# A change to a kernel

A Trainium2 kernel in Tile for eight cores. Each change is traced through the code before it is run; then its result is given, and at the end why.

## The inputs

From the reference program:

~~~python
kernel_name = 'mk_seq_preln_d1_jaxref_r4_a30834'
~~~

The reference program's inputs, by name, type and shape, before any split over the cores:

~~~text
L0_attn_x: bfloat16 [8, 512, 256]
L0_attn_w_aq: bfloat16 [256, 8, 128]
L0_attn_w_ak: bfloat16 [256, 8, 128]
L0_attn_w_av: bfloat16 [256, 8, 128]
L0_attn_w_ao: bfloat16 [8, 128, 256]
L0_ffn_centroids: bfloat16 [8, 256]
L0_ffn_ln_g: bfloat16 [8, 256]
L0_ffn_ln_b: bfloat16 [8, 256]
L0_ffn_w1: bfloat16 [8, 1024, 256]
L0_ffn_b1: bfloat16 [8, 1024]
L0_ffn_w2: bfloat16 [8, 256, 1024]
L0_ffn_b2: bfloat16 [8, 256]
~~~

## The kernel

This version passes the check below.

~~~python
import numpy as np
import ml_dtypes
import concourse.bass as bass
from concourse import mybir
from concourse.masks import make_identity
from concourse.replica_groups import get_cc_xor_peer_info
A = mybir.AluOpType
AF = mybir.ActivationFunctionType
AX = mybir.AxisListType
BF = mybir.dt.bfloat16
F32 = mybir.dt.float32
U32 = mybir.dt.uint32
I16 = mybir.dt.int16
I32 = mybir.dt.int32
ET = mybir.EngineType
PSUM = bass.MemoryType.PSUM
CORES = ("core_a", "core_b", "hbm")
T, D, H, DH, E, F = 512, 256, 8, 128, 8, 1024
NT = T // 128
CAP = 112
EPS = 1e-5
QK_LIMIT = float((60 * DH) ** 2)
def input_shard_spec():
    return {
        "L0_attn_x": (CORES, None, None),
        "L0_ffn_w1": (CORES, None, None),
        "L0_ffn_w2": (CORES, None, None),
    }
def _rope_tables():
    half = DH // 2
    pos = np.arange(T, dtype=np.float32)
    dims = np.arange(half, dtype=np.float32)
    freqs = np.power(np.float32(10000.0), -dims / np.float32(half)).astype(np.float32)
    ang = freqs[:, None] * pos[None, :]
    cos = np.concatenate([np.cos(ang)] * 2, axis=0)
    sin = np.concatenate([np.sin(ang)] * 2, axis=0)
    return np.stack([cos, sin], axis=1).astype(ml_dtypes.bfloat16)
def kernel(tc, ins, outs):
    nc = tc.nc
    V, S, G, PE = nc.vector, nc.scalar, nc.gpsimd, nc.tensor
    groups = [list(range(8))]
    pid = nc.sync.partition_id()
    rope_dram = nc.inline_tensor(_rope_tables(), name="rope_tables")
    with (
        tc.tile_pool(name="const", bufs=1) as cp,
        tc.tile_pool(name="work", bufs=2) as wp,
        tc.tile_pool(name="psum", bufs=2, space=PSUM) as pp,
    ):
        def big(dtype=F32):
            return pp.tile([128, 2, 512], F32, name="big", tag="big", bufs=2)
        def small_ps(shape, dtype=F32):
            return pp.tile(shape, dtype, name="sm", tag="sm", bufs=4)
        def load(shape, src, name, tag=None, dtype=BF):
            t = cp.tile(shape, dtype, name=name, tag=tag or name)
            nc.sync.dma_start(out=t[:], in_=src)
            return t
        xin = cp.tile([128, NT, D], BF, name="xin")
        xv = ins["L0_attn_x"][0].rearrange("(n p) d -> p n d", p=128)
        for i in range(2):
            nc.sync.dma_start(out=xin[:, 2 * i:2 * i + 2, :], in_=xv[:, 2 * i:2 * i + 2, :])
        w1n = load([128, 8, D], ins["L0_ffn_w1"][0].rearrange("(n p) d -> p n d", p=128), "w1n")
        wq = load([128, 2, H, DH], ins["L0_attn_w_aq"][:, :, :].rearrange("(n p) h d -> p n h d", p=128), "wq")
        wk = load([128, 2, H, DH], ins["L0_attn_w_ak"][:, :, :].rearrange("(n p) h d -> p n h d", p=128), "wk")
        rope = load([128, 2, T], rope_dram[:, :, :], "rope")
        wv = load([128, 2, H, DH], ins["L0_attn_w_av"][:, :, :].rearrange("(n p) h d -> p n h d", p=128), "wv")
        w2n = load([128, 2, F], ins["L0_ffn_w2"][0].rearrange("(n p) f -> p n f", p=128), "w2n")
        WX = D + 16
        rows = cp.tile([8, 3 * D + F], BF, name="rows")
        nc.sync.dma_start(out=rows[:, 0:D], in_=ins["L0_ffn_centroids"][:, :])
        nc.sync.dma_start(out=rows[:, D:2 * D], in_=ins["L0_ffn_ln_g"][:, :])
        nc.sync.dma_start(out=rows[:, 2 * D:3 * D], in_=ins["L0_ffn_ln_b"][:, :])
        nc.sync.dma_start(out=rows[:, 3 * D:3 * D + F], in_=ins["L0_ffn_b1"][:, :])
        wo = cp.tile([128, H, WX], BF, name="wo")
        nc.sync.dma_start(out=wo[:, :, 0:D], in_=ins["L0_attn_w_ao"][:, :, :].rearrange("h d m -> d h m"))
        b2r = load([8, D], ins["L0_ffn_b2"][:, :], "b2r")
        warm = cp.tile([128, 512], BF, name="warm")
        V.memset(warm[:], 0.0)
        ident = cp.tile([128, 128], BF, name="ident")
        make_identity(nc, ident[:])
        ones = cp.tile([128, 128], BF, name="ones")
        V.memset(ones[:], 1.0)
        halves = cp.tile([128, 2], BF, name="halves")
        V.memset(halves[:], 0.0)
        V.memset(halves[0:64, 0:1], 1.0)
        V.memset(halves[64:128, 1:2], 1.0)
        nhalf = cp.tile([128, 4], F32, name="nhalf")
        V.memset(nhalf[:], -0.5)
        eoff = cp.tile([1, E], BF, name="eoff")
        for e in range(E):
            V.memset(eoff[:, e:e + 1], float(e * CAP))
        order = tc.manual_schedule(engines={ET.PE, ET.DVE})
        order.__enter__()
        ps = small_ps([128, 512])
        for i in range(8):
            PE.matmul(ps[:], warm[:, 0:128], warm[:], start=True, stop=True)
        xrT = cp.tile([128, 2, T], BF, name="xrT")
        ps = small_ps([128, 2, T], BF)
        for t in range(NT):
            for d in range(2):
                PE.transpose(ps[:, d, t * 128:(t + 1) * 128], xin[:, t, d * 128:(d + 1) * 128], ident[:])
        S.activation(xrT[:], ps[:], AF.Copy)
        wmine = cp.tile([128, 2, 2048], BF, name="wmine")
        wall = cp.tile([128, 2, E, 2048], BF, name="wall")
        def prep_weights(half):
            for q in range(2):
                ps = small_ps([128, 8, 128], BF)
                for j in range(8):
                    if half == 0:
                        PE.transpose(ps[:, j, :], w1n[:, j, q * 128:(q + 1) * 128], ident[:])
                    else:
                        fb, dh = 4 * q + j // 2, j % 2
                        PE.transpose(ps[:, j, :], w2n[:, dh, fb * 128:(fb + 1) * 128], ident[:])
                dst = wmine[:, half, q * 1024:(q + 1) * 1024].rearrange("p (a b) -> p a b", a=8)
                S.activation(dst, ps[:], AF.Copy)
        xn = cp.tile([128, NT, D], BF, name="xn", tag="t_xn")
        xT = cp.tile([128, 2, T], BF, name="xT")
        wqk = cp.tile([128, 2, 8, 2, 2, 64], BF, name="wqk", tag="wqk")
        psx = small_ps([128, 2, T], BF)
        def split_heads(which, w):
            V.tensor_copy(
                wqk[:, which, :, :, :, :].rearrange("p g c h d -> p g h c d"),
                w[:].rearrange("p m (g h) (c d) -> p (m g) h c d", h=2, c=2),
            )
        if True:
            for i in range(2):
                mv = wp.tile([128, 2, 2], F32, name="mv1", bufs=2)
                for t in range(2):
                    st = wp.tile([128, 6], F32, name="st1", bufs=4)
                    V.bn_stats(st[:], xin[:, 2 * i + t, :])
                    V.bn_aggr(mv[:, t, :], st[:])
                rs = wp.tile([128, 2], F32, name="rs1", bufs=2)
                V.tensor_scalar(rs[:], mv[:, :, 1], EPS, None, A.add)
                G.tensor_tensor(rs[:], rs[:], nhalf[:, 0:2], A.pow)
                if i == 0:
                    mv0, rs0 = mv, rs
            prep_weights(0)
            for i, (mv, rs) in enumerate(((mv0, rs0), (mv, rs))):
                for t in range(2):
                    n = 2 * i + t
                    V.tensor_scalar(xn[:, n, :], xin[:, n, :], mv[:, t, 0:1], rs[:, t:t + 1], A.subtract, A.mult)
                    for d in range(2):
                        PE.transpose(psx[:, d, n * 128:(n + 1) * 128], xn[:, n, d * 128:(d + 1) * 128], ident[:])
            split_heads(0, wq)
            V.tensor_copy(xT[:], psx[:])
            split_heads(1, wk)
        ab = cp.tile([128, 4, 2, 2, T], BF, name="ab", tag="ab")
        raws, sqs, tops = {}, {}, {}
        def project(hp, which):
            ps = big()
            for c in range(2):
                for m in range(2):
                    PE.matmul(
                        ps[:, c, :], wqk[:, which, 4 * m + hp, c, :, :].rearrange("p h d -> p (h d)"), xT[:, m, :],
                        start=(m == 0), stop=(m == 1),
                    )
            raw = wp.tile([128, 2, T], BF, name="raw", bufs=3)
            S.activation(raw[:], ps[:], AF.Copy)
            raws[hp, which] = raw
            sq = wp.tile([128, 2, T], BF, name="sq", bufs=2)
            if hp < 2:
                G.tensor_tensor(sq[:], raw[:], raw[:], A.mult)
            else:
                S.activation(sq[:], ps[:], AF.Square)
            sqs.setdefault(hp, []).append(sq)
        def rotate(hp, which):
            raw = raws[hp, which]
            m1 = wp.tile([128, 2, T], BF, name="m1", bufs=1)
            m2 = wp.tile([128, 2, T], BF, name="m2", bufs=1)
            V.tensor_tensor(m1[:], raw[:], rope[:, 0:1, :].broadcast_to([128, 2, T]), A.mult)
            V.tensor_tensor(m2[:], raw[:], rope[:, 1:2, :].broadcast_to([128, 2, T]), A.mult)
            V.tensor_tensor(ab[:, hp, which, 0, :], m1[:, 0, :], m2[:, 1, :], A.subtract)
            V.tensor_tensor(ab[:, hp, which, 1, :], m1[:, 1, :], m2[:, 0, :], A.add)
        vaug = cp.tile([128, NT, H, DH + 1], BF, name="vaug")
        G.memset(vaug[:, :, :, DH:DH + 1], 1.0)
        def project_v(t):
            ps = big()
            for c in range(2):
                for m in range(2):
                    PE.matmul(
                        ps[:, c, :], xT[:, m, t * 128:(t + 1) * 128], wv[:, m, 4 * c:4 * c + 4, :],
                        start=(m == 0), stop=(m == 1),
                    )
            S.activation(vaug[:, t, :, 0:DH], ps[:].rearrange("p a (b c) -> p (a b) c", b=4), AF.Copy)
        place = {0: (0, 0), 1: (1, 0), 2: (2, 0), 3: (1, 384)}
        onrm = cp.tile([128, NT, H, DH], BF, name="onrm", tag="onrm")
        oT = cp.tile([128, H, T], BF, name="oT")
        pts = {}
        ops = {}
        def scores(hp, n):
            width = (512, 512, 256)[n]
            ps = big()
            for j in (j for j in range(4) if place[j][0] == n):
                o = place[j][1]
                w = (4 - j) * 128
                for c in range(2):
                    for h in range(2):
                        rows_ = slice(h * 64, (h + 1) * 64)
                        PE.matmul(
                            ps[:, h, o:o + w], ab[rows_, hp, 1, c, j * 128:(j + 1) * 128],
                            ab[rows_, hp, 0, c, j * 128:T],
                            start=(c == 0), stop=(c == 1),
                        )
            pt = wp.tile([128, 2, width], BF, name=f"pt{n}")
            S.activation(pt[:], ps[:, :, 0:width], AF.Exp, scale=esc[:, hp:hp + 1])
            for j in (j for j in range(4) if place[j][0] == n):
                o = place[j][1]
                G.affine_select(
                    pt[:, :, o:o + 128], pt[:, :, o:o + 128], [[0, 2], [1, 128]], A.is_ge, 0.0,
                    base=0, channel_multiplier=-1,
                )
            pts[hp, n] = pt
        esc = cp.tile([128, 4], F32, name="esc")
        bps = {}
        def bound(hp, which):
            if which == 0:
                bps[hp] = small_ps([128, 2, NT, 2])
            ps = bps[hp]
            if True:
                for t in range(NT):
                    for c in range(2):
                        PE.matmul(
                            ps[:, which, t, :], sqs[hp][which][:, c, t * 128:(t + 1) * 128], halves[:],
                            start=(c == 0), stop=(c == 1),
                        )
            if which == 0:
                return
            top = wp.tile([128, 2, 2], BF, name="top")
            V.tensor_reduce(top[:], ps[:].rearrange("p w t h -> p w h t"), AX.X, A.max)
            tops[hp] = top
        def bound2(hp):
            pt_ = small_ps([2, 2, 128], BF)
            for which in range(2):
                PE.transpose(pt_[:, which, :], tops[hp][:, which, :], ident[:])
            lim = wp.tile([2, 2], F32, name="lim")
            V.tensor_reduce(lim[:], pt_[:], AX.X, A.max)
            bad = wp.tile([2, 1], BF, name="bad")
            V.tensor_scalar(bad[:], lim[:, 0:1], lim[:, 1:2], QK_LIMIT, A.mult, A.is_gt)
            tops[hp] = bad
        def bound3(hp):
            pc = small_ps([128, 1])
            PE.matmul(pc[:], ones[0:2, :], tops[hp][:], start=True, stop=True)
            V.tensor_scalar(esc[:, hp:hp + 1], pc[:], 0.5, 1.0 / DH, A.is_lt, A.mult)
        def av(hp, i):
            ps = small_ps([128, 2, DH + 1])
            for h in range(2):
                for j in range(i + 1):
                    n, o = place[j]
                    o += (i - j) * 128
                    PE.matmul(
                        ps[:, h, :], pts[hp, n][:, h, o:o + 128], vaug[:, j, 2 * hp + h, :],
                        start=(j == 0), stop=(j == i),
                    )
            ops[hp, i] = ps
        def norm(hp, i):
            ps = ops[hp, i]
            rl = wp.tile([128, 2, 1], F32, name="rl", bufs=4)
            V.reciprocal(rl[:], ps[:, :, DH:DH + 1])
            if True:
                V.tensor_tensor(
                    onrm[:, i, 2 * hp:2 * hp + 2, :], ps[:, :, 0:DH], rl[:].broadcast_to([128, 2, DH]), A.mult
                )
            else:
                for h in range(2):
                    S.activation(onrm[:, i, 2 * hp + h, :], ps[:, h, 0:DH], AF.Copy, scale=rl[:, h, :])
        flips = {}
        def flip(hp, blocks=range(NT)):
            if hp not in flips:
                flips[hp] = small_ps([128, 2, T], BF)
            for h in range(2):
                for i in blocks:
                    PE.transpose(flips[hp][:, h, i * 128:(i + 1) * 128], onrm[:, i, 2 * hp + h, :], ident[:])
            cols = slice(blocks[0] * 128, (blocks[-1] + 1) * 128)
            V.tensor_copy(oT[:, 2 * hp:2 * hp + 2, cols], flips[hp][:, :, cols])
        iota = cp.tile([128, E * CAP], I16, name="iota", tag="w2n")
        G.iota(iota[:], [[1, E * CAP]], base=0, channel_multiplier=0)
        iota8 = cp.tile([128, 1, E], F32, name="iota8")
        G.iota(iota8[:, 0, :], [[1, E]], base=0, channel_multiplier=0, allow_small_or_imprecise_dtypes=True)
        upper = cp.tile([128, 128], BF, name="upper")
        G.affine_select(upper[:], ones[:], [[1, 128]], A.is_gt, 0.0, base=0, channel_multiplier=-1)
        cT = cp.tile([128, 2, 16], BF, name="cT")
        colp = cp.tile([128, 12, 8], F32, name="colp")
        woT = cp.tile([128, 2, H, DH], BF, name="woT", tag="wk")
        chl = wp.tile([8, 2, D], BF, name="chl", bufs=1)
        def centroid_parts():
            cmean = wp.tile([8, 1], F32, name="cmean")
            V.tensor_reduce(cmean[:], rows[:, 0:D], AX.X, A.add)
            V.tensor_scalar(cmean[:], cmean[:], 1.0 / D, None, A.mult)
            cc_ = wp.tile([8, D], F32, name="cc_", bufs=1)
            V.tensor_scalar(cc_[:], rows[:, 0:D], cmean[:], None, A.subtract)
            V.tensor_copy(chl[:, 0, :], cc_[:])
            V.tensor_tensor(chl[:, 1, :], cc_[:], chl[:, 0, :], A.subtract)
        def columns():
            ps = small_ps([128, 16, 8], BF)
            for c in range(4):
                PE.transpose(ps[:, c, :], chl[:, c % 2, (c // 2) * 128:(c // 2 + 1) * 128], ident[0:8, 0:8])
            for c in range(12):
                PE.transpose(ps[:, 4 + c, :], rows[:, D + c * 128:D + (c + 1) * 128], ident[0:8, 0:8])
            V.tensor_copy(cT[:].rearrange("p a (b c) -> p (a b) c", b=2), ps[:, 0:4, :])
            V.tensor_copy(colp[:], ps[:, 4:16, :])
        def flip_wo(m):
            ps = small_ps([128, H, DH], BF)
            for h in range(H):
                PE.transpose(ps[:, h, :], wo[:, h, m * 128:(m + 1) * 128], ident[:])
            V.tensor_copy(woT[:, m, :, :], ps[:])
        def project_centroids():
            ps = small_ps([128, H, 8])
            for h in range(H):
                for k in range(4):
                    m, part = k // 2, k % 2
                    PE.matmul(
                        ps[:, h, :], woT[:, m, h, :], cT[:, m, part * 8:(part + 1) * 8], start=(k == 0), stop=(k == 3)
                    )
            V.tensor_copy(wo[:, :, D:D + 8], ps[:])
            V.tensor_tensor(wo[:, :, D + 8:D + 16], ps[:], wo[:, :, D:D + 8], A.subtract)
        def send_weights():
            with tc.collective(replica_groups=groups, shared_outs=[wall[:]], sems=2) as cc:
                incs = [
                    cc.remote_dma_broadcast_einops(
                        wall[:, half, :, :], wmine[:, half, :], remote_sem=cc.sems[half], repeat="R p f -> S p R f"
                    )
                    for half in range(2)
                ]
                for half in range(2):
                    cc.wait_inc(cc.sems[half], incs[half], acquire=[wall[:, half, :, :]])
        def avn(hp, i):
            av(hp, i)
            norm(hp, i)
        order.__exit__(None, None, None)
        project(0, 0)
        project(0, 1)
        rotate(0, 0)
        project_v(0)
        project_v(1)
        bound(0, 0)
        bound(0, 1)
        rotate(0, 1)
        project(1, 0)
        bound2(0)
        project(1, 1)
        bound3(0)
        project_v(2)
        project_v(3)
        rotate(1, 0)
        bound(1, 0)
        bound(1, 1)
        scores(0, 0)
        prep_weights(1)
        send_weights()
        rotate(1, 1)
        scores(0, 1)
        bound2(1)
        project(2, 0)
        scores(0, 2)
        project(2, 1)
        bound3(1)
        bound(2, 0)
        avn(0, 0)
        avn(0, 1)
        rotate(2, 0)
        scores(1, 0)
        bound(2, 1)
        avn(0, 2)
        avn(0, 3)
        rotate(2, 1)
        scores(1, 1)
        bound2(2)
        project(3, 0)
        scores(1, 2)
        flip(0)
        bound3(2)
        project(3, 1)
        avn(1, 0)
        avn(1, 1)
        bound(3, 0)
        rotate(3, 0)
        scores(2, 0)
        avn(1, 2)
        bound(3, 1)
        avn(1, 3)
        scores(2, 1)
        rotate(3, 1)
        flip_wo(0)
        bound2(3)
        scores(2, 2)
        flip(1)
        centroid_parts()
        bound3(3)
        avn(2, 0)
        avn(2, 1)
        scores(3, 0)
        avn(2, 2)
        flip_wo(1)
        scores(3, 1)
        avn(2, 3)
        columns()
        scores(3, 2)
        flip(2)
        project_centroids()
        zn = cp.tile([128, NT, D], BF, name="zn", tag="t_xn")
        base = cp.tile([128, NT, D], F32, name="base", tag="wq")
        onehot = cp.tile([128, NT, E], BF, name="onehot")
        mx = cp.tile([128, NT, 8], F32, name="mx")
        mi = cp.tile([128, NT, 8], U32, name="mi")
        slot = cp.tile([128, NT, 1], F32, name="slot")
        rs2 = cp.tile([128, NT, 2], F32, name="rs2")
        mvs = cp.tile([128, NT, 2], F32, name="mvs")
        pm = cp.tile([128, NT, E * CAP], BF, name="pm", tag="wqk")
        x2 = [big(), big()]
        def x2_ps(t):
            return x2[t // 2][:, t % 2, :]
        def out_proj(t, heads):
            for h in heads:
                PE.matmul(
                    x2_ps(t)[:, 0:WX], oT[:, h, t * 128:(t + 1) * 128], wo[:, h, :], start=(h == 0), stop=(h == H - 1)
                )
            if heads[0] == 0:
                for m in range(2):
                    PE.matmul(
                        x2_ps(t)[:, D:WX], xrT[:, m, t * 128:(t + 1) * 128], cT[:, m, :], start=False, stop=False,
                    )
                PE.matmul(x2_ps(t)[:, 0:D], ident[:], xin[:, t, :], start=False, stop=False)
        poss = {}
        def choose(t):
            ps = x2_ps(t)
            aff = wp.tile([128, 8], F32, name="aff")
            V.tensor_reduce(aff[:], ps[:, D:WX].rearrange("p (x e) -> p e x", x=2), AX.X, A.add)
            V.max(mx[:, t, :], aff[:])
            V.max_index(mi[:, t, :], mx[:, t, :], aff[:])
            idx = wp.tile([128, 1], F32, name="idx")
            V.tensor_copy(idx[:], mi[:, t, 0:1])
            V.tensor_scalar(onehot[:, t, :], iota8[:, 0, :], idx[:], None, A.is_equal)
            pp_ = small_ps([128, E])
            PE.matmul(pp_[:], ones[0:1, :], eoff[:], start=True, stop=False)
            for u in range(t):
                PE.matmul(pp_[:], ones[:], onehot[:, u, :], start=False, stop=False)
            PE.matmul(pp_[:], upper[:], onehot[:, t, :], start=False, stop=True)
            poss[t] = pp_
        def stats(t):
            ps = x2_ps(t)
            mv = mvs[:, t, :]
            st = wp.tile([128, 6], F32, name="st2", bufs=4)
            V.bn_stats(st[:], ps[:, 0:D])
            V.bn_aggr(mv, st[:])
            r2 = rs2[:, t, :]
            V.tensor_scalar(r2[:, 0:1], mv[:, 1:2], EPS, None, A.add)
            V.tensor_scalar(r2[:, 1:2], mv[:, 1:2], 1.0 + EPS, EPS * EPS, A.mult, A.add)
            G.tensor_tensor(r2, r2, nhalf[:, 0:2], A.pow)
        def place_tokens(t):
            junk = wp.tile([128, E], F32, name="junk")
            V.tensor_tensor(junk[:], poss[t][:], onehot[:, t, :], A.mult)
            V.tensor_reduce(slot[:, t, :], junk[:], AX.X, A.add)
            V.tensor_scalar(pm[:, t, :], iota[:], slot[:, t, :], None, A.is_equal)
        def normalise(t):
            ps = x2_ps(t)
            r2 = rs2[:, t, :]
            nb = wp.tile([128, 2], F32, name="nb", bufs=4)
            V.tensor_scalar(nb[:], r2, mvs[:, t, 0:1], -1.0, A.mult, A.mult)
            S.activation(zn[:, t, :], ps[:, 0:D], AF.Identity, scale=r2[:, 1:2], bias=nb[:, 1:2])
            sc = wp.tile([128, 1], F32, name="sc", bufs=4)
            V.tensor_scalar(sc[:], r2[:, 0:1], 1.0, None, A.add)
            S.activation(base[:, t, :], ps[:, 0:D], AF.Identity, scale=sc[:], bias=nb[:, 0:1])
        HS = 4 * CAP
        def gather(ps, half, d, ts):
            for t in ts:
                PE.matmul(
                    ps[:, 0:HS], zn[:, t, d * 128:(d + 1) * 128], pm[:, t, half * HS:(half + 1) * HS],
                    start=(t == 0), stop=(t == NT - 1),
                )
        first, last = list(range(H - 2)), [H - 2, H - 1]
        avn(3, 0)
        avn(3, 1)
        avn(3, 2)
        avn(3, 3)
        out_proj(0, first)
        flip(3, [0])
        out_proj(1, first)
        flip(3, [1])
        out_proj(0, last)
        flip(3, [2])
        out_proj(2, first)
        out_proj(1, last)
        flip(3, [3])
        out_proj(3, first)
        out_proj(2, last)
        out_proj(3, last)
        for t in range(NT):
            choose(t)
            if t > 0:
                place_tokens(t - 1)
            stats(t)
            if t > 0:
                normalise(t - 1)
        place_tokens(NT - 1)
        normalise(NT - 1)
        gp = [small_ps([128, 512]) for d in range(2)]
        for d in range(2):
            gather(gp[d], 0, d, range(3))
        xs = cp.tile([128, 2, E, CAP], BF, name="xs", tag="w1n")
        def gathered(ps, half, d):
            for e4 in range(4):
                e = half * 4 + e4
                src = ps[:, e4 * CAP:(e4 + 1) * CAP]
                if d == 0:
                    S.activation(
                        xs[:, d, e, :], src, AF.Identity, scale=colp[:, d, e:e + 1], bias=colp[:, 2 + d, e:e + 1]
                    )
                else:
                    V.tensor_scalar(
                        xs[:, d, e, :], src, colp[:, d, e:e + 1], colp[:, 2 + d, e:e + 1], A.mult, A.add
                    )
        for d in range(2):
            gather(gp[d], 0, d, [3])
            gathered(gp[d], 0, d)
        gb = big()
        for d in range(2):
            gather(gb[:, d, :], 1, d, range(NT))
            gathered(gb[:, d, :], 1, d)
        alpha = cp.tile([128, NT, 1], F32, name="alpha")
        def gate():
            V.scalar_tensor_tensor(alpha[:], mx[:, :, 0:1], -1.0, rs2[:, :, 0:1], A.mult, A.mult)
            V.tensor_scalar(alpha[:], alpha[:], 80.0, None, A.min)
            S.activation(alpha[:], alpha[:], AF.Exp)
            V.tensor_scalar(alpha[:], alpha[:], 1.0, None, A.add)
            V.reciprocal(alpha[:], alpha[:])
        gate()
        pc = small_ps([1, E])
        for t in range(NT):
            PE.matmul(pc[:], ones[:, 0:1], onehot[:, t, :], start=(t == 0), stop=(t == NT - 1))
        checks = cp.tile([1, 4], F32, name="checks")
        redo = cp.tile([1, 1], I32, name="redo")
        V.tensor_reduce(checks[:, 0:1], pc[:], AX.X, A.max)
        V.tensor_reduce(checks[:, 1:2], esc[0:1, :], AX.X, A.min)
        V.tensor_scalar(checks[:, 2:3], checks[:, 0:1], CAP + 0.5, None, A.is_gt)
        V.tensor_scalar(checks[:, 3:4], checks[:, 1:2], 0.5 / DH, None, A.is_lt)
        V.tensor_tensor(redo[:], checks[:, 2:3], checks[:, 3:4], A.max)
        again = nc.values_load(
            redo[0:1, 0:1], engines=[ET.PE, ET.DVE, ET.Activation, ET.Pool], min_val=0, max_val=1
        )
        pmT = cp.tile([128, E, T], BF, name="pmT", tag="onrm")
        ohT = cp.tile([8, T], BF, name="ohT")
        def flip_onehot():
            ps = small_ps([8, T], BF)
            for t in range(NT):
                PE.transpose(ps[:, t * 128:(t + 1) * 128], onehot[:, t, :], ident[:])
            V.tensor_copy(ohT[:], ps[:])
        def transpose_pm(e2):
            ps = small_ps([128, 2, T], BF)
            for e_ in range(2):
                e = 2 * e2 + e_
                for t in range(NT):
                    PE.transpose(ps[0:CAP, e_, t * 128:(t + 1) * 128], pm[:, t, e * CAP:(e + 1) * CAP], ident[:])
            V.tensor_copy(pmT[0:CAP, 2 * e2:2 * e2 + 2, :], ps[0:CAP, :, :])
        ysb = cp.tile([128, E, D], BF, name="ysb", tag="wv")
        comb = [small_ps([128, 2, D]) for i in range(2)]
        def cview(t):
            return comb[t // 2][:, t % 2, :]
        def expert(e):
            ps = big()
            hps = ps[:].rearrange("p a (b c) -> p (a b) c", b=4)
            for fb in range(8):
                for d in range(2):
                    PE.matmul(
                        hps[:, fb, 0:CAP], wall[:, 0, e, d * 1024 + fb * 128:d * 1024 + (fb + 1) * 128], xs[:, d, e, :],
                        start=(d == 0), stop=(d == 1),
                    )
            hid = wp.tile([128, 8, CAP], BF, name="hid", tag="pt0")
            for fb in range(8):
                b1c = colp[:, 4 + fb, e:e + 1]
                if fb % 2 == 0:
                    S.activation(hid[:, fb, :], hps[:, fb, 0:CAP], AF.Relu, bias=b1c)
                else:
                    V.tensor_scalar(hid[:, fb, :], hps[:, fb, 0:CAP], b1c, 0.0, A.add, A.max)
            return hid
        def expert2(e, hid):
            ps = small_ps([128, D])
            for fb in range(8):
                PE.matmul(
                    ps[0:CAP, :], hid[:, fb, :], wall[:, 1, e, fb * 256:(fb + 1) * 256], start=(fb == 0), stop=(fb == 7)
                )
            if e % 2 == 0:
                V.tensor_copy(ysb[0:CAP, e, :], ps[0:CAP, :])
            else:
                S.activation(ysb[0:CAP, e, :], ps[0:CAP, :], AF.Copy)
        def combine(e):
            for t in range(NT):
                PE.matmul(
                    cview(t), pmT[0:CAP, e, t * 128:(t + 1) * 128], ysb[0:CAP, e, :],
                    start=False, stop=(e == E - 1 and t % 2 == 1),
                )
        hid = expert(0)
        flip_onehot()
        for t in range(NT):
            PE.matmul(cview(t), ohT[:, t * 128:(t + 1) * 128], b2r[:], start=(t % 2 == 0), stop=False)
        for e in range(E):
            nxt = expert(e + 1) if e + 1 < E else None
            if e < 4:
                transpose_pm(e)
            expert2(e, hid)
            hid = nxt
            if e > 0:
                combine(e - 1)
        combine(E - 1)
        outb = cp.tile([128, NT, D], BF, name="outb", tag="rope")
        for t in range(NT):
            V.scalar_tensor_tensor(outb[:, t, :], cview(t), alpha[:, t, :], base[:, t, :], A.mult, A.add)
        def exact():
            on2 = cp.tile([128, NT, H, DH], BF, name="on2", tag="onrm")
            for h in range(H):
                hp, rows_ = h // 2, slice((h % 2) * 64, (h % 2 + 1) * 64)
                for i in range(NT):
                    w = (i + 1) * 128
                    ps = small_ps([128, T])
                    for c in range(2):
                        PE.matmul(
                            ps[:, 0:w], ab[rows_, hp, 0, c, i * 128:w], ab[rows_, hp, 1, c, 0:w],
                            start=(c == 0), stop=(c == 1),
                        )
                    sc = wp.tile([128, T], F32, name="sc_", tag="m1", bufs=1)
                    V.tensor_copy(sc[:, 0:w], ps[:, 0:w])
                    G.affine_select(
                        sc[:, i * 128:w], sc[:, i * 128:w], [[-1, 128]], A.is_ge, -1e30, base=0, channel_multiplier=1
                    )
                    top = wp.tile([128, 1], F32, name="top2")
                    V.tensor_reduce(top[:], sc[:, 0:w], AX.X, A.max)
                    V.tensor_scalar(top[:], top[:], -1.0 / DH, None, A.mult)
                    pr = wp.tile([128, T], BF, name="pr_", tag="m2", bufs=1)
                    S.activation(pr[:, 0:w], sc[:, 0:w], AF.Exp, scale=1.0 / DH, bias=top[:])
                    pt_ = small_ps([128, NT, 128], BF)
                    for j in range(i + 1):
                        PE.transpose(pt_[:, j, :], pr[:, j * 128:(j + 1) * 128], ident[:])
                    prT = wp.tile([128, NT, 128], BF, name="prT", tag="raw", bufs=3)
                    V.tensor_copy(prT[:, 0:i + 1, :], pt_[:, 0:i + 1, :])
                    po = small_ps([128, DH + 1])
                    for j in range(i + 1):
                        PE.matmul(po[:], prT[:, j, :], vaug[:, j, h, :], start=(j == 0), stop=(j == i))
                    rl = wp.tile([128, 1], F32, name="rl2")
                    V.reciprocal(rl[:], po[:, DH:DH + 1])
                    V.tensor_scalar(on2[:, i, h, :], po[:, 0:DH], rl[:], None, A.mult)
                pt_ = small_ps([128, T], BF)
                for i in range(NT):
                    PE.transpose(pt_[:, i * 128:(i + 1) * 128], on2[:, i, h, :], ident[:])
                V.tensor_copy(oT[:, h, :], pt_[:])
            x2[:] = [big(), big()]
            for t in range(NT):
                out_proj(t, range(H))
                choose(t)
                stats(t)
                normalise(t)
            gate()
            flip_onehot()
            pick = wp.tile([128, NT, E], F32, name="pick")
            V.tensor_copy(pick[:], onehot[:])
            acc = cp.tile([128, NT, D], F32, name="acc", tag="w1n")
            for t in range(NT):
                ps = small_ps([128, D])
                PE.matmul(ps[:], ohT[:, t * 128:(t + 1) * 128], b2r[:], start=True, stop=True)
                V.tensor_copy(acc[:, t, :], ps[:])
            for d in range(2):
                pt_ = small_ps([128, T], BF)
                for t in range(NT):
                    PE.transpose(pt_[:, t * 128:(t + 1) * 128], zn[:, t, d * 128:(d + 1) * 128], ident[:])
                V.tensor_copy(xT[:, d, :], pt_[:])
            for e in range(E):
                xe = wp.tile([128, 2, T], BF, name="xe", tag="raw", bufs=3)
                for d in range(2):
                    V.tensor_scalar(
                        xe[:, d, :], xT[:, d, :], colp[:, d, e:e + 1], colp[:, 2 + d, e:e + 1], A.mult, A.add
                    )
                he = cp.tile([128, 8, T], BF, name="he", tag="wqk")
                for fb in range(8):
                    ps = small_ps([128, T])
                    for d in range(2):
                        PE.matmul(
                            ps[:], wall[:, 0, e, d * 1024 + fb * 128:d * 1024 + (fb + 1) * 128], xe[:, d, :],
                            start=(d == 0), stop=(d == 1),
                        )
                    S.activation(he[:, fb, :], ps[:], AF.Relu, bias=colp[:, 4 + fb, e:e + 1])
                for t in range(NT):
                    ps = small_ps([128, D])
                    for fb in range(8):
                        PE.matmul(
                            ps[:], he[:, fb, t * 128:(t + 1) * 128], wall[:, 1, e, fb * 256:(fb + 1) * 256],
                            start=(fb == 0), stop=(fb == 7),
                        )
                    V.scalar_tensor_tensor(acc[:, t, :], ps[:], pick[:, t, e:e + 1], acc[:, t, :], A.mult, A.add)
            for t in range(NT):
                V.scalar_tensor_tensor(outb[:, t, :], acc[:, t, :], alpha[:, t, :], base[:, t, :], A.mult, A.add)
        every = cp.tile([128, 8, NT, D], BF, name="every")
        with tc.collective(replica_groups=groups, shared_outs=[every[:]], sems=4) as cc:
            with tc.If(again > 0):
                exact()
            for arm in tc.SwitchCoreId([ET.Pool], n=128):
                rank = arm.logical % 8
                home = arm.logical - rank
                if rank > 0:
                    peer = get_cc_xor_peer_info(arm.logical, rank, node_id_4=arm.node_id_4)
                    for t in range(NT):
                        cc.remote_dma(
                            every[:, rank, t, :], outb[:, t, :], remote_sem=cc.sems[t],
                            pid=peer.peer_pid, routing_id=peer.peer_routing_id, dma_engine_mask=peer.peer_dma_mask,
                        )
                else:
                    cc.wait_entry_barrier(synchronizes=[every[:]])
                    for t in range(NT):
                        total = sum(
                            bin(get_cc_xor_peer_info(home + r, r, node_id_4=arm.node_id_4).peer_dma_mask).count("1")
                            for r in range(1, 8)
                        )
                        cc.wait_inc(cc.sems[t], total, acquire=[every[:, :, t, :]])
        ov = outs[0][:, :, :].rearrange("r (n p) d -> p r n d", p=128)
        with tc.If(pid == 0):
            for t in range(NT):
                nc.sync.dma_start(out=ov[:, 0, t, :], in_=outb[:, t, :])
            for t in range(NT):
                nc.sync.dma_start(out=ov[:, 1:8, t, :], in_=every[:, 1:8, t, :])
~~~

## The check

Each version is built for the chip and then run in the instruction-level simulator with its race detector on. The run must end, and the outputs must be finite and agree with the reference within bounds. A version can fail by a data race, a semaphore race, a deadlock, NaN or inf, wrong values, a read of memory that it has not written, or a refusal by the build. The simulator fills memory that was never written with NaN and refuses most reads of bytes that still belong to an earlier tile. Tile gives a tile its slot at its first write; tiles of one tag take their slots in the order in which the code first writes them, while other ready work may be reordered; a deadlock over slots is found when the kernel is built.

## Change 1, to the kernel above

~~~diff
--- before.py
+++ after.py
@@ -601,8 +601,6 @@
                 combine(e - 1)
         combine(E - 1)
         outb = cp.tile([128, NT, D], BF, name="outb", tag="rope")
-        for t in range(NT):
-            V.scalar_tensor_tensor(outb[:, t, :], cview(t), alpha[:, t, :], base[:, t, :], A.mult, A.add)
         def exact():
             on2 = cp.tile([128, NT, H, DH], BF, name="on2", tag="onrm")
             for h in range(H):
@@ -684,11 +682,14 @@
                         )
                     V.scalar_tensor_tensor(acc[:, t, :], ps[:], pick[:, t, e:e + 1], acc[:, t, :], A.mult, A.add)
             for t in range(NT):
-                V.scalar_tensor_tensor(outb[:, t, :], acc[:, t, :], alpha[:, t, :], base[:, t, :], A.mult, A.add)
+                V.scalar_tensor_tensor(base[:, t, :], acc[:, t, :], alpha[:, t, :], base[:, t, :], A.mult, A.add)
+            V.memset(alpha[:], 0.0)
         every = cp.tile([128, 8, NT, D], BF, name="every")
         with tc.collective(replica_groups=groups, shared_outs=[every[:]], sems=4) as cc:
             with tc.If(again > 0):
                 exact()
+            for t in range(NT):
+                V.scalar_tensor_tensor(outb[:, t, :], cview(t), alpha[:, t, :], base[:, t, :], A.mult, A.add)
             for arm in tc.SwitchCoreId([ET.Pool], n=128):
                 rank = arm.logical % 8
                 home = arm.logical - rank
~~~

### Trace

1. The diff by hunk.
 - Hunk 1 removes the four `V.scalar_tensor_tensor(outb[:, t, :], cview(t), ...)` before `exact()`. These read `comb` (two PSUM tiles of tag "sm"), `alpha` and `base`, and write `outb` (tag "rope").
 - Hunk 2, inside `exact()`, sends the last loop's output to `base` instead of `outb`, then adds `V.memset(alpha[:], 0.0)`.
 - Hunk 3 puts the four removed instructions inside the collective, after `with tc.If(again > 0): exact()` and before `SwitchCoreId`. No semaphore or shape changes.

2. Lifetime of `comb`. Tag "sm" has `bufs=4`. Both `comb` tiles are `[128, 2, D]` F32, 2 x 256 x 4 = 2048 bytes, one bank each. Their last reader now stands after the If, so they hold two slots throughout `exact()`, leaving two. Does anything in `exact()` need three at once?
 - First trip h=0, i=0: `ps` is written by PE and last read by `V.tensor_copy(sc[:, 0:w], ps[:, 0:w])`. Then `pt_` is written, and last read by the copy to `prT`. Then `po` is written, and last read by the `V.tensor_scalar` to `on2`. `po` takes the slot of `ps`, whose reader is an ancestor of `pr` and hence of `pt_`.
 - Trip h=0, i=3: the same chain, each tile ending before the third starts.
 - After i=3, `pt_` of `[128, T]` BF is 1024 bytes and is copied to `oT`. The last trip, h=7, is alike.

3. The later users of "sm". `choose(t)` takes `pp_`, keeping it in `poss[t]`. Does the dictionary keep it live? The only reader is `place_tokens`, which `exact()` never calls, so `pp_` ends with its last matmul for each t=0..3. `flip_onehot`, the `b2r` matmuls, the `zn` transposes and the expert matmuls each take one tile and evacuate it directly. At most one is strictly needed, with the second for overlap. The expert loop before already runs `transpose_pm` and `expert2` beside `comb` in the same two remaining slots. No cycle forms.

4. Tag "big", `bufs=2`: `x2[:] = [big(), big()]` needs both. The last earlier holder is `expert(7)`, whose `hps` is read into `hid` before the If. `comb` is not in this tag, so the change leaves it alone.

5. Could a matmul in `exact()` disturb the held sums? A `start=True` clears written-bits in its own 2 KiB bank only, per the Trainium skill's PSUM page, and clears bits rather than data. Each "sm" tile has its own bank, so `comb` keeps its finished sums; nothing accumulates into it again.

6. Values when `again` is 0: `alpha` comes from the first `gate()`, `base` from the first `normalise`, `cview` from `combine(7)`. All are written before the moved reads, and the arithmetic is identical.

7. Values when `again` is 1: `normalise(t)` rewrites `base`, `gate()` rewrites `alpha`. The new loop sets base = acc*alpha + base, F32 in place with the same access pattern, as the `acc` update above it also does. Then `alpha` is 0, after its four reads on the same engine, with Tile supplying the order. The moved instruction gives cview*0 + base. Could cview be Inf or NaN? A breached bound makes `esc` 0, giving exp(0)=1 and a finite softmax; an overflow past CAP merges tokens or drops them, still finite. The product is zero and `outb` receives the exact result.

8. Legality: the moved instruction has one PSUM tensor input, one SBUF input and a `[128,1]` scalar, written to BF in SBUF. The new form reads two SBUF tensors both starting at partition 0, so no quadrant mismatch. The memset is F32 in SBUF.

9. `outb` now gets its slot at its first write after the If. "rope" held the table whose last reads are in `rotate(3, 1)`, long past; `exact()` takes "m1", "m2", "raw", "onrm", "w1n" and "wqk", not "rope". Both paths write all of `outb` since the writes are unconditional.

10. Do the sends see it? `cc.remote_dma(every[:, rank, t, :], outb[:, t, :], ...)` and the later `nc.sync.dma_start(... in_=outb[:, t, :])` follow the writes in code, so Tile records read-after-write on `outb`. Semaphore counts in `total` are unchanged.

11. Weighing: the riskiest new access is the read of `cview(t)` after `exact()`, because it pins two of four "sm" slots. It closes on `V.tensor_copy(sc[:, 0:w], ps[:, 0:w])` and the like, which free each tile before a third is needed. No fault was found; a pass is expected.

Verdict before the run: it passes the check (chance of passing: 88 in 100).

### Result

The version deadlocked.

~~~text
concourse.bass_interp.DeadlockException: Deadlock detected!
Tile sm_1537 (needed by I-1535, BassTileConditionalBlock from kernel.py::689) is waiting for a slot of tag 'sm' (without tag= or offset=, a tile's tag is its name) of pool 'psum' (bufs=4); only 2 of that tag's slots are held (by sm_1159, sm_1160), but this control-flow block can't start until as many are free as its body uses.
If the tiles on a line above must be live at the same time, raise bufs= for their tag or give some of them another tag.
Core 0, ins I-3176, InstTensorScalarPtr from kernel.py::692 deadlocked waiting for instruction I-3175, InstMemset from kernel.py::686 to complete in instruction I-3176
Core 0, ins I-3176, InstTensorScalarPtr from kernel.py::692 deadlocked waiting for instruction I-3171, InstTensorScalarPtr from kernel.py::685 to complete in instruction I-3176
Core 0, ins I-3177, InstTensorScalarPtr from kernel.py::692 deadlocked waiting for instruction I-3172, InstTensorScalarPtr from kernel.py::685 to complete in instruction I-3177
Core 0, ins I-3177, InstTensorScalarPtr from kernel.py::692 deadlocked waiting for instruction I-3175, InstMemset from kernel.py::686 to complete in instruction I-3177
Core 0, ins I-3177, InstTensorScalarPtr from kernel.py::692 deadlocked waiting for instruction I-3176, InstTensorScalarPtr from kernel.py::692 to start in instruction I-3177
Core 0, ins I-3179, InstTensorScalarPtr from /
~~~

## Trying a fix

The build says that the `tc.If` body needs `sm_1537`, but the block cannot start until as many "sm" slots are free as its body uses. `bufs=4`, and `sm_1159` and `sm_1160` hold two, so the body needs more than the two left. Those two are likely the `comb` tiles: the change moved their last reader, `cview(t)`, behind the If. That reader (I-3176) waits for the body's memset and `base` write, while the body waits for the reader's slots. Step 2's one-at-a-time reuse inside the body does not meet this entry condition. The listing is cut at I-3177. A repair must end `comb` before the If and keep the final write behind it. PSUM is full: 4 "sm" banks plus 2 "big" tiles of 2 banks. An SBUF copy does it.

~~~diff
--- before.py
+++ after.py
@@ -602,4 +602,7 @@
         combine(E - 1)
         outb = cp.tile([128, NT, D], BF, name="outb", tag="rope")
+        csum = cp.tile([128, NT, D], F32, name="csum", tag="wk")
+        for i in range(2):
+            V.tensor_copy(csum[:, 2 * i:2 * i + 2, :], comb[i][:])
         def exact():
             on2 = cp.tile([128, NT, H, DH], BF, name="on2", tag="onrm")
@@ -690,5 +693,5 @@
                 exact()
             for t in range(NT):
-                V.scalar_tensor_tensor(outb[:, t, :], cview(t), alpha[:, t, :], base[:, t, :], A.mult, A.add)
+                V.scalar_tensor_tensor(outb[:, t, :], csum[:, t, :], alpha[:, t, :], base[:, t, :], A.mult, A.add)
             for arm in tc.SwitchCoreId([ET.Pool], n=128):
                 rank = arm.logical % 8
~~~

Both `comb` tiles now end at copies before the If, so all four "sm" slots can become free. `csum` takes 4 x 256 x 4 = 4096 bytes, exactly the size of tag "wk", whose last tile `woT` is last read in `project_centroids`; `exact()` never uses that tag, so SBUF does not grow. The copy is F32 and keeps the values. What remains is a second fault behind the cut message, such as ordering of the moved writes inside the collective; that seems unlikely. Chance of passing: 90 in 100.

The patched version passed the check.

The run confirms that ending `comb` before the If cures the deadlock and that no second fault follows; the patched version was not run on a chip. It does not show which path `again` took. The message does not print the name `comb`; that `sm_1159` and `sm_1160` are its two tiles follows from the code, where no other "sm" tile is written before the If and read after it. The try said that the listing is cut at I-3177; it is cut in the line for I-3179. "A repair must end `comb` before the If" is stronger than the run shows: the message also offers another tag, though with PSUM full its banks would have to come from "sm" or "big". The final write no longer reads PSUM directly; two copies are added.

## Why change 1 failed

Where its body uses no tile of a tag that already holds a slot, a Tile `If` starts only when as many slots of that tag are free together as its body uses; the message states this rule. The message does not print the body's count for "sm": it exceeds two, and four is likely. In the passing kernel the four reads of `cview(t)` stood before the If, so `comb` could be released first and nothing written before the block held an "sm" slot across it.

On a chip. The build stops while the instructions are being ordered, so no program exists and nothing reaches a chip.

The trace in hindsight. Step 2 asked "Does anything in `exact()` need three at once?" and answered by following data order inside the body, as if its tiles could take the two spare slots one by one. A Tile `If` schedules everything inside it as a discrete unit; that, with `comb` written before the block and read after it, called for asking what the block needs free before it starts. The exact reservation rule comes from the message.

Step 3's "No cycle forms" compares with the expert loop, which is not in a block. Step 11 named the right place, two pinned slots of four, and closed it with the same argument. The value reasoning in steps 6 and 7 agrees with the patched version, which keeps those lines and reads an F32 copy of the sums; whether its run took the `again` = 1 path is not shown.

To carry over. When a change moves the last read of a tile that the block's body does not use from before a Tile `If` to after it, subtract that tile's slots from its tag's `bufs` and check that the rest cover all the slots the block's body uses of that tag; here the block could not start because they were not free together.
